# A change to a kernel

A Trainium2 kernel in raw Bass. Each change is traced through the code before it is run; then its result is given, and at the end why.

## The inputs

From the reference program:

~~~python
kernel_name = 'mk_gnn_preln_d1_gnn_r16_8da1f6'
~~~

The reference program's inputs, by name, type and shape:

~~~text
x: float32 [6250, 64]
src: int32 [206250]
dst: int32 [206250]
edge_attr_64: float32 [206250, 64]
L0_gnn_enc_node_w: float32 [64, 64]
L0_gnn_enc_node_b: float32 [64]
L0_gnn_enc_edge_w: float32 [64, 64]
L0_gnn_enc_edge_b: float32 [64]
L0_gnn_ln_g: float32 [4, 64]
L0_gnn_ln_b: float32 [4, 64]
L0_gnn_mlp1_w: float32 [4, 64, 128]
L0_gnn_mlp1_b: float32 [4, 128]
L0_gnn_mlp_ln_g: float32 [4, 128]
L0_gnn_mlp_ln_b: float32 [4, 128]
L0_gnn_mlp2_w: float32 [4, 128, 64]
L0_gnn_mlp2_b: float32 [4, 64]
L0_gnn_t: float32 [4]
~~~

## The kernel

This version passes the check below. Parts that the changes do not touch are left out, as marked.

~~~python
import concourse.bass as bass
from concourse import mybir
from contextlib import ExitStack
N_NODES = 6250
N_EDGES = 206250
C = 64
BANK = 512
C2 = 2 * C
LAYERS = 4
P = 128
STREAMS = 4
LANES = 32
N = 256
W = 2 * N
BLOCKS = N // LANES
CHUNKS = 202
PAIRS = CHUNKS // 2
N2 = 2 * N
# ... lines 19 to 22 left out
QUARTER = CHUNKS * N
EDGE_ROWS = STREAMS * QUARTER
COLS = EDGE_ROWS // P
assert COLS * P == EDGE_ROWS and EDGE_ROWS >= N_EDGES
RUN = N2 + 1
TRACK = 4 * RUN
# ... lines 29 to 31 left out
TILES = -(-N_NODES // P)
GROUP = 7
GROUPS = TILES // GROUP
# ... lines 35 to 37 left out
FIRST = tuple(sum(WIDTHS[:i]) for i in range(NODE_GROUPS))
assert sum(WIDTHS) == TILES and max(WIDTHS) <= GROUP
FIND = 512
FIND_BLOCKS = EDGE_ROWS // FIND
SEEK = TILES + 2
assert FIND_BLOCKS * FIND == EDGE_ROWS
PIECES = 6
TARGETS = 3
EMPTY_ROW = EDGE_ROWS
MERGED_ROW = EDGE_ROWS + 1
STATE_ROWS = MERGED_ROW + TARGETS
HEADS = 2 * LANES
TRACK_PARTS = 16
TRACK_ROWS = HEADS // TRACK_PARTS
EPS_MSG = 1e-7
EPS_LN = 1e-5
BIG = 1e38
def build_program(nc, x, src, dst, dst_blocks, few, ids, attr, enc_w, edge_w, w1, w2, rows, columns, final_row, consts, out):
# ... lines 56 to 59 left out
    ds = bass.ds
# ... lines 61 to 70 left out
    with ctx:
        def sb(name, shape, dt=f32):
            return ctx.enter_context(nc.sbuf_tensor(name, shape, dt))
        def sem(name):
            return ctx.enter_context(nc.semaphore(name))
        cst = sb("cst", [P, 3 * P + TILES + 12])
        ident, down, wrap = (cst[:, P * i:P * i + P] for i in range(3))
        node_ids = cst[:, 3 * P:3 * P + TILES]
        seek_off, head_sign, head_off, head_row_base = (
            cst[:, 3 * P + TILES + 2 * i:3 * P + TILES + 2 * i + 2] for i in range(4))
        head_base = cst[:, 3 * P + TILES + 8:3 * P + TILES + 12]
        encw_s = sb("encw_s", [C + 1, C])
        edgew_s = sb("edgew_s", [P, 4 * P])
        columns_s = sb("columns_s", [P, 6 * LAYERS])
        w1_s = sb("w1_s", [C + 1, C2])
# ... lines 86 to 88 left out
        final_s = sb("final_s", [P, C])
        t_col = sb("t_col", [P, 1])
        bias_col = sb("bias_col", [P, 2])
        mix = sb("mix", [C + 1, C + 1])
# ... lines 93 to 98 left out
        eps_ln = sb("eps_ln", [P, 1])
        dst_i = sb("dst_i", [P, COLS + 1], i32)
        resets_s = sb("resets_s", [P, COLS], bf16)
        few_i = sb("few_i", [P, FIND_BLOCKS - 1 + PIECES], i32)
# ... lines 103 to 105 left out
        ids_i = sb("ids_i", [P, 3], i32)
        ids_f = sb("ids_f", [P, 3])
        seek = sb("seek", [P, SEEK])
        found = sb("found", [P, 2, SEEK])
        block_i = sb("block_i", [P, SEEK], i32)
        find_tmp = sb("find_tmp", [P, 10, SEEK])
        place = sb("place", [P, 4, SEEK], i32)
        end_i = sb("end_i", [P, TILES], i32)
        head_tmp = sb("head_tmp", [P, 5, 2])
        head_at = sb("head_at", [P, 4])
        head_place = sb("head_place", [P, 5, 2], i32)
        head_i = sb("head_i", [P, 4], i32)
        head_row_i = sb("head_row_i", [P, 2], i32)
# ... lines 119 to 127 left out
        track = [sb(f"track{u}", [P, TRACK]) for u in range(2)]
# ... lines 129 to 131 left out
        run = [sb(f"run{s}", [P, 2 * W]) for s in range(2)]
# ... lines 133 to 135 left out
        found_rows = [arena[:, 2048 + FIND * i:2048 + FIND * i + FIND].bitcast(i32) for i in range(GROUP)]
        x_s = sb("x_s", [P, TILES * C])
        h = sb("h", [P, TILES * C])
        tab = sb("tab", [P, TILES * C])
        pre = [sb(f"pre{s}", [P, GROUP * C]) for s in range(2)]
        preT = sb("preT", [C + 1, GROUP * P])
# ... lines 142 to 152 stand in the diff
        stats2 = sb("stats2", [P, GROUP * 6])
        moments2 = sb("moments2", [P, GROUP * 2])
# ... lines 155 to 164 left out
        empty = sb("empty", [1, C2])
        psum = ctx.enter_context(nc.psum_tensor("psum", [P, 8 * BANK], f32))
# ... lines 167 to 171 left out
        tails_ps = psum[0:TARGETS, 4 * BANK:4 * BANK + 6 * P]
        heads_ps = psum[0:TARGETS, 4 * BANK + 6 * P:4 * BANK + 6 * P + 2 * HEADS]
        preT_ps = psum[:, 0:GROUP * P]
        hid_ps = psum[:, 2 * BANK:2 * BANK + GROUP * C2]
        normT_ps = psum[:, 4 * BANK:4 * BANK + GROUP * P]
        conv_ps = psum[:, 6 * BANK:6 * BANK + GROUP * C]
# ... lines 178 to 183 stand in the diff
        dst_in = sem("dst_in")
        seek_in = sem("seek_in")
# ... lines 186 to 191 left out
        set_up = sem("set_up")
        made = sem("made")
        columns_ready = sem("columns_ready")
        prepare_steps = sem("prepare_steps")
        mix_ready = sem("mix_ready")
        mixed = sem("mixed")
# ... lines 198 to 215 left out
        rows_stored = [sem(f"rows_stored{s}") for s in range(2)]
        track_stored = [sem(f"track_stored{s}") for s in range(2)]
# ... lines 218 to 224 stand in the diff
        head_ready = sem("head_ready")
        carry_ready = sem("carry_ready")
# ... lines 227 to 259 left out
        enc = {k: sem("enc_" + k) for k in ("stats", "var", "dev", "rstd", "shift", "pre", "T", "Tcopy", "mm", "z")}
        pe_passed = sem("pe_passed")
        pool_passed = sem("pool_passed")
# ... lines 263 to 266 left out
        def wait(eng, s, count):
            if not (isinstance(count, int) and count <= 0):
                eng.wait_ge(s, count)
        def hold(eng, passed, s, count):
            if not (isinstance(count, int) and count <= 0):
                eng.wait_ge(s, count)
                eng.sem_inc(passed, 1)
        def chunk_quads(eng, layer, body, tail=2):
# ... lines 275 to 289 left out
        def variances(pairs):
            return pairs[:, :].rearrange("p (t m) -> p t m", m=2)[:, :, 1]
        def means(pairs):
            return pairs[:, :].rearrange("p (t m) -> p t m", m=2)[:, :, 0]
        def halves(columns):
            return columns.rearrange("p (q w) -> p q w", q=2)
        def pairs_before(layer, j, u):
            return SLOT_PAIRS[u] * layer + j
        def table_stores(layer):
            return 16 * (GROUPS + NODE_GROUPS * layer)
        def all_layers(eng, body):
# ... lines 301 to 306 stand in the diff
        def _(sp):
            def load_params(layer):
                sp.dma_start(w1_s[:, :], w1[layer]).then_inc(params_in, 16)
                sp.dma_start(w2_s[:, :], w2[layer]).then_inc(params_in, 16)
                sp.dma_start(rows_s[:, :], rows[layer]).then_inc(params_in, 16)
            def load_attr(m, u):
                wait(sp, product_done, 2 * m - 2)
                sp.dma_start(attr_s[u][:, :], attr[m]).then_inc(attr_in[u], 16)
            def load_resets(m, u):
                sp.dma_start(made_resets[u],
                             resets_v[m].unsqueeze(1).to_broadcast([STREAMS, LANES, N2])).then_inc(reset_in[u], 16)
            def store_products(m, j, u):
                sp.wait_ge(product_copied, 2 * m + 2)
                sp.wait_ge(reset_in[u], 16 * (j + 1))
# ... lines 321 to 339 stand in the diff
            sp.dma_start(state[EMPTY_ROW:EMPTY_ROW + 1, :], empty[:, :]).then_inc(empty_out, 16)
            sp.wait_ge(resets_made, 1)
# ... lines 342 to 351 left out
            with sp.Fori(0, GROUPS) as g:
                sp.wait_ge(enc["z"], g + 1)
                sp.dma_start(table_v[:, ds(g * GROUP, GROUP), :],
                             tab[:, ds(g * GROUP * C, GROUP * C)].rearrange("p (t c) -> p t c", c=C)).then_inc(table_out, 16)
            store_products(2, 1, 0)
            load_attr(4, 0)
            def layer_body(layer):
                def store_rows(n, m, u):
                    sp.wait_ge(rows_ready, n + 2)
                    sp.dma_start(state_v[m], rows_out[u][:, :]).then_inc(rows_stored[u], 16)
                def pair(n, m, j, u):
                    known = isinstance(j, int)
                    after = u if known and m + 2 >= PAIRS else m + 2
                    if isinstance(layer, int):
                        if not known or m + 2 < PAIRS:
                            sp.wait_ge(product_out[u], 16 * (j + 2))
                        if not known or m + LEAD + 1 < PAIRS:
                            load_resets(m + LEAD + 1, u)
                        if not known or m + LEAD < PAIRS:
                            store_products(m + LEAD, j + 1 + u, 1 - u)
                        if not known or m + LEAD + 2 < PAIRS:
                            load_attr(m + LEAD + 2, 1 - u)
                    final = isinstance(m, int) and m == PAIRS - 1
                    if not (isinstance(m, int) and m == 0):
                        store_rows(n - 2, m - 1, 1 - u)
                    sp.wait_ge(scanned, n + 2)
                    if not final:
                        load_edges(after, u)
                    sp.dma_start(tracks_v[m], track[u][LANES:LANES + HEADS, :]).then_inc(track_stored[u], 16)
                    if final:
                        store_rows(n, m, u)
                        load_edges(after, u)
                pair_quads(sp, layer, pair, tail=LEAD + 2 if isinstance(layer, int) else 3)
                sp.wait_ge(merged_ready, layer + 1)
                sp.dma_start(state[MERGED_ROW:MERGED_ROW + TARGETS, :], merged[:, :]).then_inc(merged_stored, 16)
                for i in range(NODE_GROUPS):
                    sp.wait_ge(tab_ready, layer * NODE_GROUPS + i + 1)
                    sp.dma_start(table_v[:, FIRST[i]:FIRST[i] + WIDTHS[i], :],
                                 tab[:, tiles(i, C)].rearrange("p (t c) -> p t c", c=C)).then_inc(table_out, 16)
# ... lines 391 to 400 left out
            sp.dma_start(out, arena[:, 0:TILES * C]).then_inc(out_stored, 16)
# ... lines 402 to 408 left out
            sp.wait_ge(resets_out, 16)
        @block.gpsimd
# ... lines 411 to 417 stand in the diff
            def layer_body(layer):
                hold(pool, pool_passed, table_out, table_stores(layer))
                def chunk(n, k, j, i, last):
                    u, st = i // 2, i % 2
                    if st == 0:
                        hold(pool, pool_passed, idx_ready, PAIRS * layer + (2 if isinstance(k, int) and k == 0 else 2 * j + u + 1))
                    for b in range(BLOCKS):
                        at = W * st + C * b
# ... lines 426 to 432 left out
                if isinstance(layer, int):
                    pool.wait_ge(head_ready, 1)
# ... lines 435 to 440 left out
                for i in range(2):
                    pool.indirect_dma_start(
                        head_rows[:, C2 * i:C2 * i + C2], None, state[0:EDGE_ROWS, :],
                        bass.IndirectOffsetOnAxis(ap=head_row_i[0:TARGETS, i:i + 1], axis=0)).then_inc(heads_in, 16)
                hold(pool, pool_passed, empty_out, 16)
                if isinstance(layer, int):
                    pool.wait_ge(end_ready, 1)
                hold(pool, pool_passed, merged_stored, 16 * (layer + 1))
                for i in range(NODE_GROUPS):
                    for tile in range(FIRST[i], FIRST[i] + WIDTHS[i]):
                        pool.indirect_dma_start(
                            ends[:, tile, :], None, state,
                            bass.IndirectOffsetOnAxis(ap=end_i[:, tile:tile + 1], axis=0)).then_inc(ends_part[i], 16)
            all_layers(pool, layer_body)
        @block.tensor
        def _(pe):
            def products(n, j, u, st):
                if st == 0:
                    pe.wait_ge(attr_in[u], 16 * (j + 1))
                wait(pe, product_copied, n)
                for q in range(2):
                    for half in range(2):
                        at, col = N2 * half + N * st, P * (2 * q + half)
# ... lines 464 to 496 stand in the diff
                    with pe.Fori(2, QUADS) as j:
                        for i in range(4):
# ... lines 499 to 504 stand in the diff
                    pe.matmul(tails_ps[:, P * i:P * i + P], tails[:, i:i + 1].to_broadcast([P, TARGETS]), ident,
                              start=True, stop=True)
                hold(pe, pe_passed, head_done, layer + 1)
                for q in range(2):
                    last = pe.matmul(heads_ps[:, HEADS * q:HEADS * q + HEADS],
                                     head_m[:, q:q + 1].to_broadcast([HEADS, TARGETS]), ident[0:HEADS, 0:HEADS],
# ... lines 511 to 519 left out
                def hidden(i):
                    n = layer * NODE_GROUPS + i
                    pe.wait_ge(preT_copied, n + 1)
                    wait(pe, norm_ready, n)
# ... lines 524 to 534 left out
                def conv(i):
                    n = layer * NODE_GROUPS + i
                    pe.wait_ge(normT_ready, n + 1)
                    wait(pe, h_added, n)
# ... lines 539 to 551 left out
            all_layers(pe, layer_body)
        @block.scalar
# ... lines 554 to 589 stand in the diff
                copy_products(0, n % 2)
            def layer_body(layer):
                def copy_idx(m, u):
                    act.activation(idx_s[u][:, :], idx_all[:, ds(m * 2 * BLOCKS, 2 * BLOCKS)], ACT.Copy).then_inc(idx_ready, 1)
                def messages(n, j, i):
                    s, u, st = i % 2, i // 2, i % 2
                    act.wait_ge(summed, n + 1)
                    if st == 0:
                        wait(act, track_stored[u], 16 * pairs_before(layer, j, u))
                    for q in range(2):
                        at = RUN * q + N * st
                        last = act.activation(message[u][:, at:at + N], turned[s][:, N * q:N * q + N], ACT.Relu,
                                              bias=bias_col[:, q:q + 1])
                    last.then_inc(message_done, 1)
                def logits(n, i):
                    s, u, st = i % 2, i // 2, i % 2
                    act.wait_ge(message_done, n + 1)
                    act.activation(halves(logit[s]), halves(message[u])[:, :, N * st:N * st + N], ACT.Copy,
                                   scale=t_col[:, :]).then_inc(logit_done, 1)
# ... lines 609 to 672 left out
                def relu_norm(i):
# ... lines 674 to 676 left out
                    act.activation(normT[:, 0:WIDTHS[i] * P], normT_ps[:, 0:WIDTHS[i] * P], ACT.Relu,
                                   bias=w2_s[:, C + 1:C + 2], scale=w2_s[:, C:C + 1]).then_inc(normT_ready, 1)
                def spread_h(i):
                    n = layer * NODE_GROUPS + i
                    act.wait_ge(var2_ready, n + 1)
                    act.activation(dev2[:, 0:WIDTHS[i]], variances(moments2)[:, 0:WIDTHS[i]], ACT.Sqrt,
                                   bias=eps_ln[:, :]).then_inc(dev2_ready, 1)
# ... lines 684 to 694 left out
            all_layers(act, layer_body)
        @block.vector
# ... lines 697 to 712 stand in the diff
            v.tensor_scalar(piece_bias[:, :], piece_dst, ids_f[:, 2:3], None, ALU.is_equal).then_inc(seek_steps, 1)
            v.tensor_tensor(head_tmp[:, 0, :], piece_dst[:, 4:6], piece_dst[:, 1:3], ALU.not_equal).then_inc(seek_steps, 1)
            v.wait_ge(seek_steps, 4)
            v.tensor_tensor(piece_bias[:, 4:6], piece_bias[:, 4:6], head_tmp[:, 0, :], ALU.mult).then_inc(seek_steps, 1)
# ... lines 717 to 722 stand in the diff
                    v.wait_ge(seek_steps, 6 + max(t - 1, 0))
                    v.tensor_scalar((norm, square_junk)[t % 2][:, 0:FIND_BLOCKS - 1], lasts, seek[:, t:t + 1], 0.0, ALU.is_le, ALU.add,
                                    accum_out=found[:, 0, t:t + 1]).then_inc(seek_steps, 1)
                v.wait_ge(seek_steps, 6 + group[-1] + 1)
# ... lines 727 to 738 stand in the diff
                v.tensor_copy(arena[:, 0:COLS + 1], dst_i[:, :]).then_inc(set_up, 1)
                v.wait_ge(set_up, 1)
                v.tensor_tensor(apart, arena[:, 1:COLS + 1], arena[:, 0:COLS], ALU.not_equal).then_inc(set_up, 1)
# ... lines 742 to 862 stand in the diff
                steps = 2 * layer
                v.tensor_scalar(t_col[:, :], columns_s[:, ds(layer * 6 + 4, 1)], 1.0, None, ALU.mult)
                v.tensor_tensor(bias_col[:, :], columns_s[:, ds(layer * 6, 2)], columns_s[:, ds(layer * 6 + 2, 2)],
                                ALU.add).then_inc(columns_ready, 1)
                hold(v, dve_passed, columns_ready, layer + 1)
                v.tensor_scalar(mix[0:C, C:C + 1], columns_s[0:C, ds(layer * 6 + 5, 1)], EPS_MSG, None, ALU.add).then_inc(mix_ready, 1)
# ... lines 869 to 871 left out
                v.tensor_scalar(mean_junk[:, C:C2], b2_row, -1.0 / C, 0.0, ALU.mult, ALU.add,
                                accum_out=neg_means[:, 1:2]).then_inc(prepare_steps, 1)
# ... lines 874 to 876 left out
                hold(v, dve_passed, mixed, layer + 1)
                v.tensor_scalar(mean_junk[0:C + 1, :], small_ps[0:C + 1, 0:C2], -1.0 / C2, 0.0, ALU.mult, ALU.add,
                                accum_out=neg_means[0:C + 1, 2:3]).then_inc(prepare_steps, 1)
# ... lines 880 to 885 stand in the diff
                    v.transpose(turned[s].rearrange("p (q b e) -> p b q e", q=2, e=LANES),
# ... lines 887 to 893 left out
                def run_maxima(n, j, i):
# ... lines 895 to 900 left out
                    for q in range(2):
                        at = RUN * q + N * st + 1
# ... lines 903 to 969 left out
                def leave(k):
# ... lines 971 to 976 stand in the diff
                k = CLOSE - 1
# ... lines 978 to 1112 left out
    at = [QUARTER * i for i in range(STREAMS)]
    pieces = dst[[at[1] - 1, at[1], at[3] - 1, at[3], at[2] - 1, at[2]]]
    few = np.concatenate([dst[FIND - 1:-FIND:FIND], pieces])[None]
    ids = np.zeros((P, 3), np.int32)
# ... lines 1117 to 1129 left out
    lane = np.arange(P)
# ... lines 1131 to 1135 left out
    consts = np.concatenate([
        np.eye(P), np.eye(P, k=1), wrap, lane[:, None] + P * np.arange(TILES)[None],
        both(-1.0 * first_head, full(0)),
        both(np.where(first_head, -1, 1), full(1)),
        both(np.where(first_head, at[2] - 1, -at[2] - 1), full(-at[2] - 1)),
        both(full(N2), full(2 * N2)),
# ... lines 1142 to 1148 left out
    columns = np.concatenate([
        on_lanes(incoming_beta), on_lanes(per_layer(g["enc_edge_b"])), wide(g["t"][:, None])[:, None, :, 0], on_channels[:, None]], axis=1)
# ... lines 1151 to 1174 left out
~~~

## The check

Each version is built for the chip and then run in the instruction-level simulator with its race detector on. The run must end, and the outputs must be finite and agree with the reference within bounds. A version can fail by a data race, a semaphore race, a deadlock, NaN or inf, wrong values, a read of memory that it has not written, or a refusal by the build. The simulator fills memory that was never written with NaN and refuses most reads of bytes that still belong to an earlier tile.

## Change 1, to the kernel above

~~~diff
--- before.py
+++ after.py
@@ -142,11 +142,14 @@
         norm = sb("norm", [P, GROUP * C2])
         normT = sb("normT", [P, GROUP * C2])
         square_junk = sb("square_junk", [P, GROUP * C2])
-        stats = sb("stats", [P, GROUP * 6])
-        moments = sb("moments", [P, GROUP * 2])
-        dev = sb("dev", [P, GROUP])
-        rstd = sb("rstd", [P, GROUP])
-        shift = sb("shift", [P, GROUP])
+        stats = sb("stats", [P, TILES * 6])
+        moments = sb("moments", [P, TILES * 2])
+        dev = sb("dev", [P, TILES])
+        rstd = sb("rstd", [P, TILES])
+        shift = sb("shift", [P, TILES])
+        shifted_s = sb("shifted_s", [P, 2 * TILES])
+        seek_half = sb("seek_half", [P, SEEK])
+        count_junk = [sb(f"count_junk{s}", [P, FIND], bf16) for s in range(2)]
         square_sum = sb("square_sum", [P, GROUP])
         dev1 = sb("dev1", [P, GROUP])
         rstd1 = sb("rstd1", [P, GROUP])
@@ -178,6 +181,9 @@
         small_ps = psum[:, 7 * BANK:8 * BANK]
         quot_ps = psum[:, 7 * BANK:7 * BANK + GROUP * C]
         gamma_ps = psum[:, 7 * BANK + GROUP * C:8 * BANK]
+        encT_ps = [psum[0:C, 2 * BANK * s:2 * BANK * s + GROUP * P] for s in range(2)]
+        encT = [preT, normT[0:C + 1, :]]
+        enc_ps = [conv_ps, psum[:, 4 * BANK:4 * BANK + GROUP * C]]
         const_in = sem("const_in")
         params_in = sem("params_in")
         x_in = sem("x_in")
@@ -218,7 +224,10 @@
         seek_steps = sem("seek_steps")
         block_found = sem("block_found")
         block_in = [sem(f"block_in{i}") for i in range(GROUP)]
-        counted = sem("counted")
+        counted_dve = sem("counted_dve")
+        counted_act = sem("counted_act")
+        columns_in = sem("columns_in")
+        halves_ready = sem("halves_ready")
         shifted = sem("shifted")
         end_steps = sem("end_steps")
         end_ready = sem("end_ready")
@@ -301,6 +310,14 @@
             body(0)
             with eng.Fori(1, LAYERS) as layer:
                 body(layer)
+        def group_of(g):
+            return range(GROUP * g, min(GROUP * g + GROUP, SEEK))
+        def counts_until(t):
+            g = t // GROUP
+            done = sum(len(group_of(i)) for i in range(g % 2, g, 2)) + t - GROUP * g + 1
+            return (counted_dve if g % 2 else counted_act), done
+        counts_dve = sum(len(group_of(g)) for g in range(1, GROUPS + 1, 2))
+        counts_act = SEEK - counts_dve
         def tiles(i, width):
             return slice(FIRST[i] * width, (FIRST[i] + WIDTHS[i]) * width)
         @block.sync
@@ -321,19 +338,19 @@
                 sp.dma_start(edge_rows[m], made_s[u][:, :]).then_inc(product_out[u], 16)
             def load_edges(m, u):
                 sp.dma_start(edges[u][:, :], edge_rows[m]).then_inc(edges_in[u], 16)
+            sp.dma_start(few_i[:, :], few.to_broadcast([P, FIND_BLOCKS - 1 + PIECES])).then_inc(seek_in, 16)
+            sp.dma_start(ids_i[:, :], ids).then_inc(seek_in, 16)
+            sp.dma_start(cst[:, :], consts).then_inc(seek_in, 16)
             sp.dma_start(edgew_s[:, :], edge_w).then_inc(const_in, 16)
             load_attr(0, 0)
+            sp.dma_start(x_s[:, :], x).then_inc(x_in, 16)
             load_attr(1, 1)
-            sp.dma_start(few_i[:, :], few.to_broadcast([P, FIND_BLOCKS - 1 + PIECES])).then_inc(seek_in, 16)
-            sp.dma_start(ids_i[:, :], ids).then_inc(seek_in, 16)
-            sp.dma_start(cst[:, :], consts).then_inc(const_in, 16)
-            sp.dma_start(x_s[:, :], x).then_inc(x_in, 16)
             sp.dma_start(encw_s[:, :], enc_w).then_inc(const_in, 16)
+            sp.dma_start(columns_s[:, :], columns).then_inc(columns_in, 16)
+            sp.dma_start(final_s[:, :], final_row).then_inc(columns_in, 16)
+            load_params(0)
             sp.dma_start(dst_i[:, :], dst).then_inc(dst_in, 16)
-            sp.dma_start(columns_s[:, :], columns).then_inc(const_in, 16)
-            sp.dma_start(final_s[:, :], final_row).then_inc(const_in, 16)
             sp.dma_start(idx_all[:, :], src).then_inc(idx_in, 16)
-            load_params(0)
             for u in range(2):
                 load_attr(2 + u, u)
             sp.wait_ge(made, 1)
@@ -411,7 +428,8 @@
         def _(pool):
             for t in range(SEEK):
                 hold(pool, pool_passed, block_found, t // GROUP + 1)
-                hold(pool, pool_passed, counted, t - GROUP + 1)
+                if t >= GROUP:
+                    hold(pool, pool_passed, *counts_until(t - GROUP))
                 pool.indirect_dma_start(
                     found_rows[t % GROUP], None, dst_blocks,
                     bass.IndirectOffsetOnAxis(ap=block_i[:, t:t + 1], axis=0)).then_inc(block_in[t % GROUP], 16)
@@ -464,33 +482,45 @@
                         last = pe.matmul(made_ps[:, N * q:N * q + N], edgew_s[:, col:col + P], attr_s[u][:, at:at + N],
                                          start=(half == 0), stop=(half == 1))
                 last.then_inc(product_done, 1)
-            pe.wait_ge(const_in, 80)
+            pe.wait_ge(const_in, 32)
+            pe.wait_ge(seek_in, 48)
             for n in range(4):
                 products(n, 0, n // 2, n % 2)
-            with pe.Fori(0, GROUPS) as g:
-                hold(pe, pe_passed, enc["pre"], g + 1)
+            def encode_turn(g):
+                pe.wait_ge(enc["pre"], g + 1)
+                wait(pe, enc["Tcopy"], g - 1)
                 for i in range(GROUP):
-                    last = pe.transpose(preT_ps[0:C, P * i:P * i + P], pre[0][:, C * i:C * i + C], ident)
+                    last = pe.transpose(encT_ps[g % 2][:, P * i:P * i + P], pre[g % 2][:, C * i:C * i + C], ident)
                 last.then_inc(enc["T"], 1)
+            def encode_product(g):
                 pe.wait_ge(enc["Tcopy"], g + 1)
+                wait(pe, enc["z"], g - 1)
                 for i in range(GROUP):
-                    last = pe.matmul(conv_ps[:, C * i:C * i + C], preT[:, P * i:P * i + P], encw_s[:, :],
+                    last = pe.matmul(enc_ps[g % 2][:, C * i:C * i + C], encT[g % 2][:, P * i:P * i + P], encw_s[:, :],
                                      start=True, stop=True)
                 last.then_inc(enc["mm"], 1)
+            def mix_weights(layer):
+                pe.wait_ge(mix_ready, layer + 1)
+                hold(pe, pe_passed, params_in, 48 * (layer + 1))
+                pe.matmul(small_ps[0:C + 1, 0:C2], mix[:, :], w1_s[:, :], start=True, stop=True).then_inc(mixed, 1)
+            encode_turn(0)
+            for g in range(GROUPS):
+                if g + 1 < GROUPS:
+                    encode_turn(g + 1)
+                encode_product(g)
+                if g == 2:
+                    mix_weights(0)
             for n in range(4, 6):
                 products(n, 1, 0, n % 2)
-            pe.wait_ge(counted, SEEK)
+            pe.wait_ge(counted_dve, counts_dve)
+            pe.wait_ge(halves_ready, 1)
             for i in range(2):
                 pe.matmul(small_ps[:, TILES * i:TILES * i + TILES], down, found[:, i, 0:TILES], start=True, stop=False,
                           skip_group_check=True)
                 last = pe.matmul(small_ps[:, TILES * i + 1:TILES * i + TILES], wrap, found[:, i, 0:TILES - 1], start=False,
                                  stop=True, skip_group_check=True)
             last.then_inc(shifted, 1)
-            pe.wait_ge(end_ready, 1)
             def layer_body(layer):
-                pe.wait_ge(mix_ready, layer + 1)
-                hold(pe, pe_passed, params_in, 48 * (layer + 1))
-                pe.matmul(small_ps[0:C + 1, 0:C2], mix[:, :], w1_s[:, :], start=True, stop=True).then_inc(mixed, 1)
                 if isinstance(layer, int):
                     products(6, 1, 1, 0)
                     products(7, 1, 1, 1)
@@ -499,6 +529,8 @@
                             products(4 * j + i, j, i // 2, i % 2)
                     for n in range(4 * QUADS, CHUNKS):
                         products(n, QUADS, 0, n % 2)
+                else:
+                    mix_weights(layer)
                 pe.wait_ge(weights_ready, layer + 1)
                 hold(pe, pe_passed, tail_ready, layer + 1)
                 for i in range(6):
@@ -554,36 +586,55 @@
         def _(act):
             def copy_products(u, st):
                 act.activation(made_s[u][:, W * st:W * st + W], made_ps, ACT.Copy).then_inc(product_copied, 1)
+            def count_in_block(t):
+                counted, done = counts_until(t)
+                act.wait_ge(block_in[t % GROUP], 16 * (t // GROUP + 1))
+                wait(act, counted, done - 2)
+                act.activation(count_junk[done % 2][:, :], found_rows[t % GROUP], ACT.Sign, bias=seek_half[:, t:t + 1],
+                               scale=-1.0, accum_out=found[:, 1, t:t + 1]).then_inc(counted, 1)
+            def encode_norm(g):
+                wait(act, enc["T"], g - 1)
+                for i in range(GROUP):
+                    t = g * GROUP + i
+                    last = act.activation(pre[g % 2][:, C * i:C * i + C], x_s[:, C * t:C * t + C], ACT.Relu,
+                                          bias=shift[:, t:t + 1], scale=rstd[:, t:t + 1])
+                last.then_inc(enc["pre"], 1)
+            def encode_copy(g):
+                act.wait_ge(enc["T"], g + 1)
+                wait(act, enc["mm"], g - 1)
+                act.activation(encT[g % 2][0:C, :], encT_ps[g % 2], ACT.Copy).then_inc(enc["Tcopy"], 1)
+            def encode_table(g):
+                act.wait_ge(enc["mm"], g + 1)
+                act.activation(tab[:, g * GROUP * C:(g + 1) * GROUP * C], enc_ps[g % 2], ACT.Copy).then_inc(enc["z"], 1)
+            act.wait_ge(made, 1)
             for n in range(4):
                 act.wait_ge(product_done, n + 1)
                 copy_products(n // 2, n % 2)
-            act.wait_ge(made, 1)
-            def encode_dev(g):
-                act.wait_ge(enc["var"], g + 1)
-                act.activation(dev[:, :], variances(moments), ACT.Sqrt, bias=eps_ln[:, :]).then_inc(enc["dev"], 1)
-            def encode_norm(g):
-                act.wait_ge(enc["shift"], g + 1)
-                for i in range(GROUP):
-                    last = act.activation(pre[0][:, C * i:C * i + C], x_s[:, ds(g * GROUP * C + i * C, C)], ACT.Relu,
-                                          bias=shift[:, i:i + 1], scale=rstd[:, i:i + 1])
-                last.then_inc(enc["pre"], 1)
-            def encode_tail(g, last):
-                if not last:
-                    encode_dev(g + 1)
-                act.wait_ge(enc["T"], g + 1)
-                act.activation(preT[0:C, :], preT_ps[0:C, :], ACT.Copy).then_inc(enc["Tcopy"], 1)
-                if not last:
+                for t in range(2 * n, min(2 * n + 2, GROUP)):
+                    count_in_block(t)
+            act.wait_ge(enc["var"], 1)
+            act.activation(dev[:, :], variances(moments), ACT.Sqrt, bias=eps_ln[:, :]).then_inc(enc["dev"], 1)
+            act.wait_ge(enc["shift"], 1)
+            encode_norm(0)
+            encode_norm(1)
+            encode_copy(0)
+            for g in range(1, GROUPS):
+                if g + 1 < GROUPS:
                     encode_norm(g + 1)
-                act.wait_ge(enc["mm"], g + 1)
-                act.activation(tab[:, ds(g * GROUP * C, GROUP * C)], conv_ps, ACT.Copy).then_inc(enc["z"], 1)
-            encode_dev(0)
-            encode_norm(0)
-            with act.Fori(0, GROUPS - 1) as g:
-                encode_tail(g, False)
-            encode_tail(GROUPS - 1, True)
+                encode_copy(g)
+                encode_table(g - 1)
+                if 1 <= g <= 3:
+                    for t in range(2 * GROUP + (0, 2, 5)[g - 1], 2 * GROUP + (2, 5, 7)[g - 1]):
+                        count_in_block(t)
+                if 4 <= g <= 6:
+                    for t in range(4 * GROUP + (0, 2, 5)[g - 4], 4 * GROUP + (2, 5, 7)[g - 4]):
+                        count_in_block(t)
+            encode_table(GROUPS - 1)
             act.wait_ge(idx_in, 16)
             for u in range(2):
                 act.activation(idx_s[u][:, :], idx_all[:, 2 * BLOCKS * u:2 * BLOCKS * u + 2 * BLOCKS], ACT.Copy).then_inc(idx_ready, 1)
+            for t in group_of(6):
+                count_in_block(t)
             for n in range(4, 6):
                 act.wait_ge(product_done, n + 1)
                 act.wait_ge(product_out[0], 16)
@@ -697,16 +748,12 @@
         def _(v):
             v.memset(eps_ln[:, :], EPS_LN)
             v.memset(preT[C:C + 1, :], 1.0)
+            v.memset(normT[C:C + 1, :], 1.0)
             v.memset(empty[:, 0:C], 1.0)
-            v.memset(empty[:, C:C2], -EPS_MSG)
-            v.memset(h[:, :], 0.0)
-            for u in range(2):
-                v.memset(track[u][:, :], 0.0)
-            v.memset(run[1][:, :], 0.0).then_inc(made, 1)
-            v.wait_ge(seek_in, 32)
+            v.memset(empty[:, C:C2], -EPS_MSG).then_inc(made, 1)
+            v.wait_ge(seek_in, 48)
             v.tensor_copy(few_f[:, :], few_i[:, :])
             v.tensor_copy(ids_f[:, :], ids_i[:, :]).then_inc(seek_steps, 1)
-            v.wait_ge(const_in, 80)
             v.tensor_copy(seek[:, 0:TILES], node_ids)
             v.wait_ge(seek_steps, 1)
             v.tensor_tensor(seek[:, TILES:SEEK], ids_f[:, 0:2], seek_off, ALU.add).then_inc(seek_steps, 1)
@@ -717,6 +764,7 @@
             v.wait_ge(seek_steps, 5)
             v.tensor_scalar(piece_bias[:, :], piece_bias[:, :], BIG, -BIG, ALU.mult, ALU.add).then_inc(seek_steps, 1)
             v.wait_ge(seek_steps, 6)
+            v.tensor_scalar(seek_half[:, :], seek[:, :], 0.5, None, ALU.add)
             v.tensor_copy(mix[:, :], ident[0:C + 1, 0:C + 1])
             def find_blocks(group):
                 for t in group:
@@ -727,12 +775,11 @@
                 v.tensor_copy(block_i[:, group[0]:group[-1] + 1], found[:, 0, group[0]:group[-1] + 1]).then_inc(block_found, 1)
             def count_in_blocks(group):
                 for t in group:
+                    counted, done = counts_until(t)
                     v.wait_ge(block_in[t % GROUP], 16 * (t // GROUP + 1))
-                    wait(v, counted, t - 1)
-                    v.tensor_scalar(run[0][:, FIND * (t % 2):FIND * (t % 2) + FIND], found_rows[t % GROUP], seek[:, t:t + 1], 0.0, ALU.is_le, ALU.add,
+                    wait(v, counted, done - 2)
+                    v.tensor_scalar(run[0][:, FIND * (done % 2):FIND * (done % 2) + FIND], found_rows[t % GROUP], seek[:, t:t + 1], 0.0, ALU.is_le, ALU.add,
                                     accum_out=found[:, 1, t:t + 1]).then_inc(counted, 1)
-            def group_of(g):
-                return range(GROUP * g, min(GROUP * g + GROUP, SEEK))
             def mark_resets():
                 apart = tab[:, 0:COLS]
                 v.wait_ge(dst_in, 16)
@@ -742,121 +789,7 @@
                 v.wait_ge(set_up, 2)
                 v.tensor_scalar(resets_s[:, :], apart, -BIG, None, ALU.mult).then_inc(resets_made, 1)
                 v.wait_ge(resets_made, 1)
-            find_blocks(group_of(0))
-            mark_resets()
-            v.wait_ge(x_in, 16)
-            for g in range(GROUPS):
-                for i in range(GROUP):
-                    at = (g * GROUP + i) * C
-                    last = v.bn_stats(stats[:, 6 * i:6 * i + 6], x_s[:, at:at + C])
-                last.then_inc(enc["stats"], 1)
-                v.wait_ge(enc["stats"], g + 1)
-                for i in range(GROUP):
-                    last = v.bn_aggr(moments[:, 2 * i:2 * i + 2], stats[:, 6 * i:6 * i + 6])
-                last.then_inc(enc["var"], 1)
-                find_blocks(group_of(g + 1))
-                v.wait_ge(enc["dev"], g + 1)
-                wait(v, enc["pre"], g)
-                v.reciprocal(rstd[:, :], dev[:, :]).then_inc(enc["rstd"], 1)
-                v.wait_ge(enc["rstd"], g + 1)
-                v.scalar_tensor_tensor(shift[:, :], means(moments), -1.0, rstd[:, :], ALU.mult,
-                                       ALU.mult).then_inc(enc["shift"], 1)
-                count_in_blocks(group_of(g))
-            count_in_blocks(group_of(GROUPS))
-            v.wait_ge(enc["pre"], GROUPS)
-            v.tensor_tensor(x_s[:, :].rearrange("p (t c) -> p t c", c=C), x_s[:, :].rearrange("p (t c) -> p t c", c=C),
-                            final_s[:, :].unsqueeze(1).to_broadcast([P, TILES, C]), ALU.add)
-            q1, q2, q3 = (float(QUARTER * i) for i in range(1, 4))
-            v.wait_ge(counted, SEEK)
-            end_count = 0
-            def step(instruction):
-                instruction.then_inc(end_steps, 1)
-            upto_all = find_tmp[:, 0, :]
-            upto, first, last_in, first_in, odd, even_at, odd_at, row, part, has = (find_tmp[:, i, 0:TILES] for i in range(10))
-            v.scalar_tensor_tensor(upto_all, found[:, 0, :], float(FIND), found[:, 1, :], ALU.mult, ALU.add).then_inc(end_steps, 1)
-            v.wait_ge(end_steps, 1)
-            at, sign, off, low, lane = (head_tmp[:, i, :] for i in range(5))
-            v.tensor_scalar(at, upto_all[:, TILES:SEEK], q1, q3, ALU.max, ALU.min).then_inc(end_steps, 1)
-            v.wait_ge(end_steps, 2)
-            v.tensor_tensor(at, at, head_sign, ALU.mult).then_inc(end_steps, 1)
-            v.wait_ge(end_steps, 3)
-            v.tensor_tensor(at, at, head_off, ALU.add).then_inc(end_steps, 1)
-            v.wait_ge(end_steps, 4)
-            at_i, pair_i, low_i, lane_i, block_at = (head_place[:, i, :] for i in range(5))
-            v.tensor_copy(at_i, at).then_inc(end_steps, 1)
-            v.wait_ge(end_steps, 5)
-            v.tensor_scalar(pair_i, at_i, 9, None, ALU.logical_shift_right)
-            v.tensor_scalar(low_i, at_i, N2 - 1, None, ALU.bitwise_and)
-            v.tensor_scalar(lane_i, at_i, LANES - 1, None, ALU.bitwise_and)
-            v.tensor_scalar(block_at, at_i, 5, 2 * BLOCKS - 1, ALU.logical_shift_right, ALU.bitwise_and).then_inc(end_steps, 1)
-            v.wait_ge(end_steps, 6)
-            v.tensor_copy(at, pair_i)
-            v.tensor_copy(low, low_i)
-            v.tensor_copy(lane, lane_i)
-            v.tensor_copy(off, block_at).then_inc(end_steps, 1)
-            v.wait_ge(end_steps, 7)
-            v.scalar_tensor_tensor(head_at[:, :], at[:, 0:1].to_broadcast([P, 4]), float(TRACK_ROWS * TRACK), head_base, ALU.mult, ALU.add)
-            v.scalar_tensor_tensor(lane, lane, float(2 * BLOCKS), off, ALU.mult, ALU.add).then_inc(end_steps, 1)
-            v.wait_ge(end_steps, 8)
-            v.tensor_tensor(head_at[:, :], head_at[:, :], low[:, 0:1].to_broadcast([P, 4]), ALU.add)
-            v.scalar_tensor_tensor(at, at, float(STREAMS * N2), lane, ALU.mult, ALU.add).then_inc(end_steps, 1)
-            v.wait_ge(end_steps, 9)
-            v.tensor_copy(head_i[:, :], head_at[:, :])
-            v.tensor_tensor(at, at, head_row_base, ALU.add).then_inc(end_steps, 1)
-            v.wait_ge(end_steps, 10)
-            v.tensor_copy(head_row_i[:, :], at).then_inc(head_ready, 1)
-            v.wait_ge(shifted, 1)
-            v.tensor_copy(has, small_ps[:, TILES:2 * TILES]).then_inc(end_steps, 1)
-            v.wait_ge(end_steps, 11)
-            v.scalar_tensor_tensor(first, small_ps[:, 0:TILES], float(FIND), has, ALU.mult, ALU.add)
-            v.tensor_scalar(last_in, upto, q1, None, ALU.is_gt).then_inc(end_steps, 1)
-            v.wait_ge(end_steps, 12)
-            v.scalar_tensor_tensor(odd, upto, q2, last_in, ALU.is_gt, ALU.subtract)
-            v.scalar_tensor_tensor(last_in, upto, q2, last_in, ALU.is_gt, ALU.add)
-            v.tensor_scalar(first_in, first, q1, None, ALU.is_ge)
-            v.tensor_tensor(has, upto, first, ALU.is_gt).then_inc(end_steps, 1)
-            v.wait_ge(end_steps, 13)
-            v.scalar_tensor_tensor(odd, upto, q3, odd, ALU.is_gt, ALU.subtract)
-            v.scalar_tensor_tensor(last_in, upto, q3, last_in, ALU.is_gt, ALU.add)
-            v.scalar_tensor_tensor(first_in, first, q2, first_in, ALU.is_ge, ALU.add).then_inc(end_steps, 1)
-            v.wait_ge(end_steps, 14)
-            v.scalar_tensor_tensor(first_in, first, q3, first_in, ALU.is_ge, ALU.add)
-            v.scalar_tensor_tensor(even_at, last_in, -float(QUARTER), upto, ALU.mult, ALU.add)
-            v.scalar_tensor_tensor(odd_at, last_in, float(QUARTER), first, ALU.mult, ALU.subtract).then_inc(end_steps, 1)
-            v.wait_ge(end_steps, 15)
-            v.tensor_tensor(odd_at, odd_at, even_at, ALU.subtract).then_inc(end_steps, 1)
-            v.wait_ge(end_steps, 16)
-            v.scalar_tensor_tensor(odd_at, odd_at, float(QUARTER), odd, ALU.add, ALU.mult).then_inc(end_steps, 1)
-            v.wait_ge(end_steps, 17)
-            v.scalar_tensor_tensor(even_at, odd_at, -1.0, even_at, ALU.add, ALU.add).then_inc(end_steps, 1)
-            v.wait_ge(end_steps, 18)
-            at_i, pair_i, lane_i, block_at = (place[:, i, 0:TILES] for i in range(4))
-            v.tensor_copy(at_i, even_at).then_inc(end_steps, 1)
-            v.wait_ge(end_steps, 19)
-            v.tensor_scalar(pair_i, at_i, 9, None, ALU.logical_shift_right)
-            v.tensor_scalar(lane_i, at_i, LANES - 1, None, ALU.bitwise_and)
-            v.tensor_scalar(block_at, at_i, 5, 2 * BLOCKS - 1, ALU.logical_shift_right, ALU.bitwise_and).then_inc(end_steps, 1)
-            v.wait_ge(end_steps, 20)
-            v.tensor_copy(odd, pair_i)
-            v.tensor_copy(odd_at, lane_i)
-            v.tensor_copy(even_at, block_at).then_inc(end_steps, 1)
-            v.wait_ge(end_steps, 21)
-            v.scalar_tensor_tensor(row, odd, float(STREAMS * N2 // N2), last_in, ALU.mult, ALU.add)
-            v.scalar_tensor_tensor(even_at, odd_at, float(2 * BLOCKS), even_at, ALU.mult, ALU.add)
-            v.tensor_tensor(part, first_in, last_in, ALU.is_ge).then_inc(end_steps, 1)
-            v.wait_ge(end_steps, 22)
-            v.scalar_tensor_tensor(row, row, float(N2), even_at, ALU.mult, ALU.add)
-            v.tensor_tensor(odd, first_in, last_in, ALU.is_lt).then_inc(end_steps, 1)
-            v.wait_ge(end_steps, 23)
-            v.tensor_tensor(row, row, part, ALU.mult)
-            v.scalar_tensor_tensor(odd, first_in, float(MERGED_ROW), odd, ALU.add, ALU.mult).then_inc(end_steps, 1)
-            v.wait_ge(end_steps, 24)
-            v.tensor_tensor(row, row, odd, ALU.add).then_inc(end_steps, 1)
-            v.wait_ge(end_steps, 25)
-            v.scalar_tensor_tensor(row, row, -float(EMPTY_ROW), has, ALU.add, ALU.mult).then_inc(end_steps, 1)
-            v.wait_ge(end_steps, 26)
-            v.tensor_scalar(end_i[:, :], row, float(EMPTY_ROW), None, ALU.add).then_inc(end_ready, 1)
-            def layer_body(layer):
+            def prepare(layer):
                 v.memset(maxima[0][:, 0:1], -BIG)
                 v.memset(maxima[0][:, RUN:RUN + 1], -BIG).then_inc(carry_ready, 1)
                 hold(v, dve_passed, carry_ready, layer + 1)
@@ -880,6 +813,139 @@
                 hold(v, dve_passed, prepare_steps, steps + 2)
                 v.tensor_scalar(w1c_s[:, :], small_ps[0:C + 1, 0:C2], neg_means[0:C + 1, 2:3], None, ALU.add).then_inc(weights_ready, 1)
                 hold(v, dve_passed, weights_ready, layer + 1)
+            find_blocks(group_of(0))
+            find_blocks(group_of(1))
+            v.wait_ge(x_in, 16)
+            for t in range(TILES):
+                last = v.bn_stats(stats[:, 6 * t:6 * t + 6], x_s[:, C * t:C * t + C])
+            last.then_inc(enc["stats"], 1)
+            v.wait_ge(enc["stats"], 1)
+            for t in range(TILES):
+                last = v.bn_aggr(moments[:, 2 * t:2 * t + 2], stats[:, 6 * t:6 * t + 6])
+            last.then_inc(enc["var"], 1)
+            find_blocks(group_of(2))
+            v.wait_ge(enc["dev"], 1)
+            v.reciprocal(rstd[:, :], dev[:, :]).then_inc(enc["rstd"], 1)
+            v.wait_ge(enc["rstd"], 1)
+            v.scalar_tensor_tensor(shift[:, :], means(moments), -1.0, rstd[:, :], ALU.mult, ALU.mult).then_inc(enc["shift"], 1)
+            count_in_blocks(group_of(1))
+            find_blocks(group_of(3))
+            mark_resets()
+            find_blocks(group_of(4))
+            for u in range(2):
+                v.memset(track[u][:, :], 0.0)
+            v.memset(run[1][:, :], 0.0).then_inc(set_up, 1)
+            v.wait_ge(columns_in, 32)
+            v.wait_ge(set_up, 3)
+            count_in_blocks(group_of(3))
+            find_blocks(group_of(5))
+            find_blocks(group_of(6))
+            prepare(0)
+            count_in_blocks(group_of(5))
+            find_blocks(group_of(7))
+            v.memset(h[:, :], 0.0)
+            count_in_blocks(group_of(7))
+            v.wait_ge(counted_act, counts_act)
+            for g in range(0, GROUPS, 2):
+                signs = found[:, 1, GROUP * g:GROUP * g + GROUP]
+                last = v.tensor_scalar(signs, signs, 0.5, FIND / 2.0, ALU.mult, ALU.add)
+            last.then_inc(halves_ready, 1)
+            q1, q2, q3 = (float(QUARTER * i) for i in range(1, 4))
+            v.wait_ge(shifted, 1)
+            v.tensor_copy(shifted_s[:, :], small_ps[:, 0:2 * TILES]).then_inc(halves_ready, 1)
+            def find_ends():
+                v.wait_ge(halves_ready, 2)
+                upto_all = find_tmp[:, 0, :]
+                upto, first, last_in, first_in, odd, even_at, odd_at, row, part, has = (find_tmp[:, i, 0:TILES] for i in range(10))
+                v.scalar_tensor_tensor(upto_all, found[:, 0, :], float(FIND), found[:, 1, :], ALU.mult, ALU.add).then_inc(end_steps, 1)
+                v.wait_ge(end_steps, 1)
+                at, _, off, low, lane = (head_tmp[:, i, :] for i in range(5))
+                v.tensor_scalar(at, upto_all[:, TILES:SEEK], q1, q3, ALU.max, ALU.min).then_inc(end_steps, 1)
+                v.wait_ge(end_steps, 2)
+                v.tensor_tensor(at, at, head_sign, ALU.mult).then_inc(end_steps, 1)
+                v.wait_ge(end_steps, 3)
+                v.tensor_tensor(at, at, head_off, ALU.add).then_inc(end_steps, 1)
+                v.wait_ge(end_steps, 4)
+                at_i, pair_i, low_i, lane_i, block_at = (head_place[:, i, :] for i in range(5))
+                v.tensor_copy(at_i, at).then_inc(end_steps, 1)
+                v.wait_ge(end_steps, 5)
+                v.tensor_scalar(pair_i, at_i, 9, None, ALU.logical_shift_right)
+                v.tensor_scalar(low_i, at_i, N2 - 1, None, ALU.bitwise_and)
+                v.tensor_scalar(lane_i, at_i, LANES - 1, None, ALU.bitwise_and)
+                v.tensor_scalar(block_at, at_i, 5, 2 * BLOCKS - 1, ALU.logical_shift_right, ALU.bitwise_and).then_inc(end_steps, 1)
+                v.wait_ge(end_steps, 6)
+                v.tensor_copy(at, pair_i)
+                v.tensor_copy(low, low_i)
+                v.tensor_copy(lane, lane_i)
+                v.tensor_copy(off, block_at).then_inc(end_steps, 1)
+                v.wait_ge(end_steps, 7)
+                v.scalar_tensor_tensor(head_at[:, :], at[:, 0:1].to_broadcast([P, 4]), float(TRACK_ROWS * TRACK), head_base, ALU.mult, ALU.add)
+                v.scalar_tensor_tensor(lane, lane, float(2 * BLOCKS), off, ALU.mult, ALU.add).then_inc(end_steps, 1)
+                v.wait_ge(end_steps, 8)
+                v.tensor_tensor(head_at[:, :], head_at[:, :], low[:, 0:1].to_broadcast([P, 4]), ALU.add)
+                v.scalar_tensor_tensor(at, at, float(STREAMS * N2), lane, ALU.mult, ALU.add).then_inc(end_steps, 1)
+                v.wait_ge(end_steps, 9)
+                v.tensor_copy(head_i[:, :], head_at[:, :])
+                v.tensor_tensor(at, at, head_row_base, ALU.add).then_inc(end_steps, 1)
+                v.wait_ge(end_steps, 10)
+                v.tensor_copy(head_row_i[:, :], at).then_inc(head_ready, 1)
+                v.tensor_copy(has, shifted_s[:, TILES:2 * TILES]).then_inc(end_steps, 1)
+                v.wait_ge(end_steps, 11)
+                v.scalar_tensor_tensor(first, shifted_s[:, 0:TILES], float(FIND), has, ALU.mult, ALU.add)
+                v.tensor_scalar(last_in, upto, q1, None, ALU.is_gt).then_inc(end_steps, 1)
+                v.wait_ge(end_steps, 12)
+                v.scalar_tensor_tensor(odd, upto, q2, last_in, ALU.is_gt, ALU.subtract)
+                v.scalar_tensor_tensor(last_in, upto, q2, last_in, ALU.is_gt, ALU.add)
+                v.tensor_scalar(first_in, first, q1, None, ALU.is_ge)
+                v.tensor_tensor(has, upto, first, ALU.is_gt).then_inc(end_steps, 1)
+                v.wait_ge(end_steps, 13)
+                v.scalar_tensor_tensor(odd, upto, q3, odd, ALU.is_gt, ALU.subtract)
+                v.scalar_tensor_tensor(last_in, upto, q3, last_in, ALU.is_gt, ALU.add)
+                v.scalar_tensor_tensor(first_in, first, q2, first_in, ALU.is_ge, ALU.add).then_inc(end_steps, 1)
+                v.wait_ge(end_steps, 14)
+                v.scalar_tensor_tensor(first_in, first, q3, first_in, ALU.is_ge, ALU.add)
+                v.scalar_tensor_tensor(even_at, last_in, -float(QUARTER), upto, ALU.mult, ALU.add)
+                v.scalar_tensor_tensor(odd_at, last_in, float(QUARTER), first, ALU.mult, ALU.subtract).then_inc(end_steps, 1)
+                v.wait_ge(end_steps, 15)
+                v.tensor_tensor(odd_at, odd_at, even_at, ALU.subtract).then_inc(end_steps, 1)
+                v.wait_ge(end_steps, 16)
+                v.scalar_tensor_tensor(odd_at, odd_at, float(QUARTER), odd, ALU.add, ALU.mult).then_inc(end_steps, 1)
+                v.wait_ge(end_steps, 17)
+                v.scalar_tensor_tensor(even_at, odd_at, -1.0, even_at, ALU.add, ALU.add).then_inc(end_steps, 1)
+                v.wait_ge(end_steps, 18)
+                at_i, pair_i, lane_i, block_at = (place[:, i, 0:TILES] for i in range(4))
+                v.tensor_copy(at_i, even_at).then_inc(end_steps, 1)
+                v.wait_ge(end_steps, 19)
+                v.tensor_scalar(pair_i, at_i, 9, None, ALU.logical_shift_right)
+                v.tensor_scalar(lane_i, at_i, LANES - 1, None, ALU.bitwise_and)
+                v.tensor_scalar(block_at, at_i, 5, 2 * BLOCKS - 1, ALU.logical_shift_right, ALU.bitwise_and).then_inc(end_steps, 1)
+                v.wait_ge(end_steps, 20)
+                v.tensor_copy(odd, pair_i)
+                v.tensor_copy(odd_at, lane_i)
+                v.tensor_copy(even_at, block_at).then_inc(end_steps, 1)
+                v.wait_ge(end_steps, 21)
+                v.scalar_tensor_tensor(row, odd, float(STREAMS * N2 // N2), last_in, ALU.mult, ALU.add)
+                v.scalar_tensor_tensor(even_at, odd_at, float(2 * BLOCKS), even_at, ALU.mult, ALU.add)
+                v.tensor_tensor(part, first_in, last_in, ALU.is_ge).then_inc(end_steps, 1)
+                v.wait_ge(end_steps, 22)
+                v.scalar_tensor_tensor(row, row, float(N2), even_at, ALU.mult, ALU.add)
+                v.tensor_tensor(odd, first_in, last_in, ALU.is_lt).then_inc(end_steps, 1)
+                v.wait_ge(end_steps, 23)
+                v.tensor_tensor(row, row, part, ALU.mult)
+                v.scalar_tensor_tensor(odd, first_in, float(MERGED_ROW), odd, ALU.add, ALU.mult).then_inc(end_steps, 1)
+                v.wait_ge(end_steps, 24)
+                v.tensor_tensor(row, row, odd, ALU.add).then_inc(end_steps, 1)
+                v.wait_ge(end_steps, 25)
+                v.scalar_tensor_tensor(row, row, -float(EMPTY_ROW), has, ALU.add, ALU.mult).then_inc(end_steps, 1)
+                v.wait_ge(end_steps, 26)
+                v.tensor_scalar(end_i[:, :], row, float(EMPTY_ROW), None, ALU.add).then_inc(end_ready, 1)
+            def add_final():
+                v.wait_ge(enc["pre"], GROUPS)
+                v.tensor_tensor(x_s[:, :].rearrange("p (t c) -> p t c", c=C), x_s[:, :].rearrange("p (t c) -> p t c", c=C),
+                                final_s[:, :].unsqueeze(1).to_broadcast([P, TILES, C]), ALU.add)
+            def layer_body(layer):
+                if not isinstance(layer, int):
+                    prepare(layer)
                 def turn_edges(n, j, i):
                     s, u, st = i % 2, i // 2, i % 2
                     v.wait_ge(rows_in[i], 16 * BLOCKS * (pairs_before(layer, j, u) + 1))
@@ -971,6 +1037,9 @@
                     turn_sums(*here(k))
                 for i in range(4):
                     chunk(layer * CHUNKS + i, i, 0, i)
+                if isinstance(layer, int):
+                    find_ends()
+                    add_final()
                 with v.Fori(1, (CHUNKS - 6) // 4) as j:
                     for i in range(4):
                         chunk(layer * CHUNKS + 4 * j + i, 4 * j + i, j, i)
~~~

### Trace

1. Hunks in the diff's order.
- `stats`, `moments`, `dev`, `rstd`, `shift` grow to TILES; `shifted_s`, `seek_half`, `count_junk` are new.
- PSUM views: `encT_ps` (two slots), `enc_ps`; `encT` is `preT` and `normT` in SBUF.
- Semaphores: `counted` splits into `counted_dve` and `counted_act`; `columns_in` and `halves_ready` are new.
- Helpers: `group_of`, `counts_until`, totals.
- SP: load order, with `cst` moved to `seek_in` and columns to `columns_in`.
- Pool: slot reuse waits through `counts_until`.
- PE: encoder unrolled and double-buffered, `mix_weights(0)` moved between encoder groups, `end_ready` wait gone.
- ACT: counts even groups with Sign, unrolled encoder.
- DVE: memsets moved, statistics done at once, `mark_resets` moved later, `prepare` and `find_ends` turned into functions.

2. Numbers. TILES = 49, GROUP = 7, GROUPS = 7, SEEK = 51. Groups 1, 3, 5, 7 give `counts_dve` = 7+7+7+2 = 23, and `counts_act` = 28. For t = 0, `counts_until` gives (act, 1); for t = 14 it gives 7+1 = 8; for t = 48, 21+7 = 28. For t = 7 it gives (dve, 1), and for t = 50 it gives 21+2 = 23. The counts agree with the emission order on each engine.

3. Load semaphores. `edgew_s` and `encw_s` bring `const_in` to 32, the value PE waits for. `few_i`, `ids_i` and `cst` bring `seek_in` to 48, and DVE and PE wait for all 48. `columns_s` and `final_s` bring `columns_in` to 32, waited for before `prepare(0)` and `add_final`. Every wait is on a full total, which is what the Trainium skill's page on DMA asks for. Closed.

4. Is the Sign count right? The input is the block, scale -1, bias `seek + 0.5`. An element at or below seek gives +1, otherwise -1, so the sum is 2c - 512. The later `0.5, FIND / 2.0` gives c - 256 + 256 = c. `seek_half` is written on DVE before the first `find_blocks`, and ACT reaches it through `block_found`, Pool and `block_in`. The even columns are rescaled after `counted_act` reaches 28. Closed.

5. Does `mix_weights(0)` inside the encoder deadlock? PE stops there after turn(3) and product(2), so `enc["T"]` = 4 and `enc["mm"]` = 3. `mix_ready` comes from DVE `prepare(0)`, after `count_in_blocks(group_of(3))`. That needs gathers 21..27, which need ACT counts 14..20. ACT ends those at g = 3, which needs T >= 4 (`encode_copy(3)`) and mm >= 3 (`encode_table(2)`); both are reached. Turn(3) needs pre >= 4, from `encode_norm(3)` at g = 2, whose own wait is for T >= 2. No cycle.
The first counts also close: gathers 0..6 need `block_found` 1, and DVE posts it without waiting on ACT. Gathers 7..13 wait for ACT counts, which sit among the product copies.

6. PSUM. `encT_ps` spans columns 0..895 (banks 0, 1) and 1024..1919 (banks 2, 3); `enc_ps` lies in bank 6 and bank 4, 448 columns each. Turn(2) waits for `Tcopy` 1, so slot 0 is emptied first. Product(2) waits for z >= 1, so bank 6 is emptied first. The place of `made_ps` is on left-out lines and is not used here.

7. SBUF slots of the encoder. `pre[0]` is rewritten by `encode_norm(2)` after T >= 1, and `encT[0]` by `encode_copy(2)` after mm >= 1. Row C of `preT` and `normT` is set to 1.0 before `made`, which ACT waits for. These close.

8. Moved block: `mark_resets`. Its scratch is `apart = tab[:, 0:COLS]`. QUARTER = 202*256 = 51712, EDGE_ROWS = 206848, COLS = 1616. So DVE writes columns 0..1615 of `tab` with `v.tensor_tensor(apart, arena[:, 1:COLS + 1], arena[:, 0:COLS], ALU.not_equal)` and then reads them into `resets_s`. The arena side reaches column 1616 and `found_rows` starts at 2048, so that part is clear.

9. Who else touches those columns? `encode_table(g)` on ACT writes `tab[:, g * GROUP * C:(g + 1) * GROUP * C]`, 448 columns each: g = 0 is 0..447, g = 1 is 448..895, g = 2 is 896..1343, g = 3 is 1344..1791. All four overlap the scratch. SP then stores each group to the table after `enc["z"]`.

10. Does anything order the two? Formerly `mark_resets()` stood before the first `bn_stats`, so its end came before `enc["stats"]`, `enc["var"]` and every encoder write. Now the DVE order is: shift (increments `enc["shift"]`), count group 1, find group 3, `mark_resets()`, find group 4. `mark_resets` waits only on `dst_in`, `set_up` 1 and 2, and `resets_made`; none comes from ACT's table writes.
On the ACT side, `encode_table(0)` follows `enc["shift"]`, norms 0..2, copies 0 and 1, and `mm` >= 1. PE's `mm` depends on ACT and `encw_s` only. Nothing there waits for `resets_made`.

11. Could the count chain order them indirectly? ACT count 14 follows `encode_table(0)` and waits for gather 14, hence `block_found` 3 and DVE's count of t = 7. Both precede `mark_resets` on DVE and do not include it. In the other direction, DVE count group 1 needs ACT counts 0..6, which precede `encode_table(0)`. `block_found` 5 is the first signal after `mark_resets`; it reaches ACT at count 28, after `encode_table(3)` in the g = 4 trip. DVE first depends on ACT's counts 14..20 in count group 3, after `mark_resets`. So tables 0 to 2 and the scratch pass are unordered in both directions.

12. Consequence. ACT and DVE write the same bytes of `tab` with no wait between them, and DVE reads `apart` while ACT may overwrite it. The Trainium skill's architecture page says the engines run in parallel and synchronise only through semaphores. Wrong table rows or wrong resets could follow, but the detector meets the unordered accesses on any schedule.

13. Remaining places. `track` and `run[1]` are zeroed on DVE before `set_up` 3, ahead of its layer use. The `shifted_s` copy waits for `shifted`, and `find_ends` waits for `halves_ready` 2. `add_final` waits for `enc["pre"]` 7 before rewriting `x_s`. No earlier fault appears.

14. Forecast: the steps above find no cycle or miscount in the semaphores, and the arithmetic holds. The moved `mark_resets` still uses `tab[:, 0:1616]` as scratch while ACT fills the same columns, with no ordering edge. A data race between DVE and ACT on `tab` is expected first, ahead of any wrong value it would cause.

Verdict before the run: it fails with a data race (chance of passing: 4 in 100).

### Result

The version failed with a data race.

~~~text
RaceCondition: Single-core race (core 0)
WRITE(tab) without proper synchronization with prior op WRITE(tab) which is Activation instruction #36, but this WRITE is only synchronized with Activation instructions through #12.
Prior Instruction I-2651 : ACT Activation wait:S[enc_mm]>=1 out=[dt.float32@tab_set:[[3136, 128], [1, 448]]] in=[dt.float32@psum_set+3072:[[4096, 128], [1, 448]], 0, 1, 0] func=ActivationFunctionType.Copy  update:S[enc_z]++1
Current Instruction I-3937 : DVE TensorTensor wait:S[set_up]>=1 out=[dt.float32@tab_set:[[3136, 128], [1, 1616]]] in=[dt.float32@arena_set+1:[[6272, 128], [1, 1616]], dt.float32@arena_set:[[6272, 128], [1, 1616]]] op=AluOpType.not_equal  update:S[set_up]++1
~~~

## Trying a fix

Steps 9 to 11 found this. I-3937 is the DVE `not_equal` into 1616 columns; I-2651, Activation #36, is `encode_table(0)`, 448 columns, while DVE has synchronized only through #12. A repair needs disjoint scratch; `h` is idle until its later `memset`, and keeps the moved position.

~~~diff
--- before.py
+++ after.py
@@ -782,5 +782,5 @@
                                     accum_out=found[:, 1, t:t + 1]).then_inc(counted, 1)
             def mark_resets():
-                apart = tab[:, 0:COLS]
+                apart = h[:, 0:COLS]
                 v.wait_ge(dst_in, 16)
                 v.tensor_copy(arena[:, 0:COLS + 1], dst_i[:, :]).then_inc(set_up, 1)
~~~

`h` has 3136 columns, so 1616 fit. DVE waits for `resets_made` before it goes on, and `v.memset(h[:, :], 0.0)` comes later on the same engine, so no scratch reaches the layers. ACT then owns `tab` during the encoder, with no new semaphore or space. The risk is a left-out view or early use of `h`, or a race hidden so far, such as one over the bank of `made_ps` and the second `enc_ps` slot. Chance of passing: 77 in 100.

The patched version passed the check.

The pass confirms that `h` is free at the moved block's place. Disjoint scratch is not the only repair, as the try has it: a wait on ACT for `resets_made` before `encode_table(0)` would also order the two, but that was not run. The patch cures the fault: the scratch pass and ACT's table writes, as well as SP's reads of `tab`, no longer share bytes, and no wait is added. It gives up no part of the change. That `h` is idle there rested partly on left-out lines, and the run bears it out in the simulator; it was not run on a chip.

## Why change 1 failed

A block that borrows a tensor as scratch needs a semaphore path to every other engine that touches those bytes. The Trainium skill's architecture page gives the reason: engines run in parallel and synchronise only through semaphores. Before the change, the scratch pass ended on DVE before `enc["stats"]` was raised, and every encoder write followed from that semaphore. On a chip, flags could stand in place of table rows, or the resets could be corrupted; not run.

The trace in hindsight. The forecast was right, and by the true cause. Steps 8 to 11 decided it. Steps 8 and 9 hold when recounted, and step 11 for tables 0 to 2.

One clause of step 10 is too narrow: PE's `mm` does not depend on ACT and `encw_s` only, because PE first also waits for `seek_in` 48 and `attr_in`. Neither the loads of `cst`, `few_i` and `ids_i` nor those of the first two `attr_s` wait for `resets_made`, so the conclusion of the step stands.

Step 6 left `made_ps` aside because its lines are left out. The patched version keeps every other line of the change and passed as a whole, so the simulator met no deadlock, wrong Sign count or PSUM race at the places of steps 4 to 7. No run tested those hunks one by one.

To carry over. When a block that borrows another tensor as scratch is moved, check for every read or write of those bytes on another engine that a semaphore path orders it either before or after the block at its new place. One of the two directions is enough.
